# A change to a kernel

A Trainium2 kernel in raw Bass. Each change is traced through the code before it is run; then its result is given, and at the end why.

## The inputs

From the reference program:

~~~python
kernel_name = 'mk_vit_tower_cls_d2_tok_img1024_r4_108501'
~~~

The reference program's inputs, by name, type and shape:

~~~text
x: float32 [8, 1, 512, 256]
cls_tok: float32 [1, 1, 256]
L0_tok_w_qkv: float32 [768, 256]
L0_tok_b_qkv: float32 [768]
L0_tok_w_out: float32 [256, 256]
L0_tok_b_out: float32 [256]
L0_attn_W_alpha_w: float32 [256, 256]
L0_attn_W_alpha_b: float32 [256]
L0_attn_W_B_w: float32 [256, 256]
L0_attn_W_B_b: float32 [256]
L0_attn_W_C_w: float32 [256, 256]
L0_attn_W_C_b: float32 [256]
L0_attn_D_param: float32 [256]
L0_attn_ln_w: float32 [256]
L0_attn_ln_b: float32 [256]
L0_ffn_w1: float32 [1024, 256]
L0_ffn_conv_w: float32 [1024, 1, 3]
L0_ffn_conv_b: float32 [1024]
L0_ffn_w2: float32 [256, 1024]
L1_attn_W_in: float32 [1024, 256]
L1_attn_conv_w: float32 [512, 1, 4]
L1_attn_conv_b: float32 [512]
L1_attn_A_log: float32 [512, 16]
L1_attn_W_dt: float32 [512, 64]
L1_attn_b_dt: float32 [512]
L1_attn_W_B: float32 [16, 256]
L1_attn_W_C: float32 [16, 256]
L1_attn_W_out: float32 [256, 512]
L1_ffn_w_gate: float32 [1024, 256]
L1_ffn_w_up: float32 [1024, 256]
L1_ffn_w_down: float32 [256, 1024]
~~~

## The kernel

This version passes the check below. Parts that the changes do not touch are left out, as marked.

~~~python
from contextlib import ExitStack
import numpy as np
import concourse.bass as bass
from concourse import mybir
F32 = mybir.dt.float32
BF16 = mybir.dt.bfloat16
ALU = mybir.AluOpType
ACT = mybir.ActivationFunctionType
AX_X = mybir.AxisListType.X
RADD = bass.bass_isa.ReduceOp.add
B, S, D = 8, 512, 256
T = S + 1
P = 128
KT = D // P
H, HD = 16, 16
HG = 4
NG = H // HG
QT = S // P
HID = 1024
HT = HID // P
DI, NS, DTR = 512, 16, 64
DT = DI // P
PAIR = 2
# ... lines 24 to 26 left out
ROUND = 1.5 * 2.0 ** 23
SPLIT = T // 2 + 1
# ... lines 29 to 31 left out
KROWS = ROWS_MAX + 3
# ... lines 33 to 36 left out
for _name, _k in (("bq", 2), ("bk", 2), ("bo", 2), ("lnw", 2), ("lnb", 2), ("ba", 2), ("bB", 2), ("bC", 2),
                  ("Dp", 2), ("cls", 2), ("cw", 3 * HT), ("cb", HT), ("mw", 4 * DT), ("mb", DT), ("bdt", DT),
                  ("alog", DT * NS)):
    VEC[_name] = _n
    _n += _k
NVEC = _n
SETUP_POOL = 6
SETUP_DVE = 6 + 5 + 2 + 15 + 1
# ... lines 45 to 50 stand in the diff
Q_STEPS = (3, 3, 4, 5)
GU_ORDER = ["G0", "G1"] + [n for c in range(HT - 2) for n in (f"G{c + 2}", f"U{c}")] + [f"U{HT - 2}", f"U{HT - 1}"]
def plan_fills():
    order = []
    def each(*names):
        for p in range(PAIR):
            order.extend((n, p) for n in names)
    def ln(q):
# ... lines 59 to 66 stand in the diff
    each("a0", "a1", "u0", "u1")
# ... lines 68 to 74 stand in the diff
    each(*[f"d{c}" for c in range(DT)])
# ... lines 76 to 81 stand in the diff
    each(*GU_ORDER)
    quantiser(3)
    each("y0", "y1")
# ... lines 85 to 91 stand in the diff
LAG_ST, LAG_PV = 6, 10
M_TILE = 1
STEPS = HEADS + LAG_PV
O_STEP = LAG_PV + H + 3
TAIL_DVE = 2
TAIL_ORDER = (2, 0, 3, 1)
# ... lines 98 to 109 left out
UNITS = {k: i for i, k in enumerate(plan_units())}
def build(nc, x, w, scratch, out):
    with ExitStack() as ctx:
        def sb(name, shape, dt=F32):
            return ctx.enter_context(nc.sbuf_tensor(name, shape, dt))
        signals = []
        def signal(name):
            signals.append(ctx.enter_context(nc.semaphore(name)))
            return signals[-1]
# ... lines 119 to 136 left out
        ident = sb("ident", [P, P])
# ... lines 138 to 143 left out
        onorm = sb("onorm", [P, NG, S])
# ... lines 145 to 148 left out
        big = sb("big", [P, 2 * (2 * HT * T + 16)])
        mid = sb("mid", [P, PAIR * 4 * DT * T])
        probs = big[:, 0:2 * HG * QT * S].rearrange("p (b j k q) -> p b j k q", b=2, j=HG, k=QT)
        qkf = big[:, 0:PAIR * 4 * S].rearrange("p (b t q) -> p b t q", b=PAIR, t=4)
        mb = mid[:, 0:H * S].bitcast(BF16)
        q_stack = mb[:, 0:H * S].rearrange("p (h q) -> p h q", h=H)
        k_stack = mb[:, H * S:2 * H * S].rearrange("p (h q) -> p h q", h=H)
        vaug = mid[:, H * S:H * S + PAIR * QT * H * 32].rearrange("p (b k h e) -> p b k h e", b=PAIR, k=QT, h=H)
        o_ = H * S + PAIR * QT * H * 32
# ... lines 158 to 167 stand in the diff
        def big_sq(p):
            o = p * 2 * W8 + KT * T
            return big[:, o:o + KT * T].rearrange("p (c t) -> p c t", c=KT)
        def big4(p, n):
            o = p * 2 * W8 + 2 * KT * T + n * DT * T
            return big[:, o:o + DT * T].rearrange("p (c t) -> p c t", c=DT)
        def mid2(p, n):
            o = p * 4 * DT * T + n * KT * T
            return mid[:, o:o + KT * T].rearrange("p (c t) -> p c t", c=KT)
        def mid1(p, n):
            o = p * 4 * DT * T + n * T
            return mid[:, o:o + T]
        def mid4(p, n):
            o = p * 4 * DT * T + n * DT * T
            return mid[:, o:o + DT * T].rearrange("p (c t) -> p c t", c=DT)
# ... lines 183 to 188 stand in the diff
            return big[:, o:o + W4].rearrange("p (c t) -> p c t", c=DT)
        def c_row(i):
            o = 5 * W4 + (i % 2) * S
            return big[:, o:o + S]
        def b_row(i):
            o = 5 * W4 + 2 * S + (i % 2) * S
            return big[:, o:o + S]
# ... lines 196 to 198 left out
        def slot(name, p, rows=P):
            s, _ = FILLS[name, p]
            o = s * 2 * BANK + BANK - SPLIT
            return psum[0:rows, o:o + T]
        def flat_slot(name, p):
            s, _ = FILLS[name, p]
            return psum[:, s * 2 * BANK:s * 2 * BANK + BANK]
        def chunk(name, p, c):
            s, _ = FILLS[name, p]
# ... lines 208 to 223 left out
        pe_done, act_done, dve_done, pool_done = (
            ctx.enter_context(nc.semaphore(f"{n}_done")) for n in ("pe", "act", "dve", "pool"))
# ... lines 226 to 233 left out
        full = [signal(f"slot{k}_full") for k in range(4)]
# ... lines 235 to 240 left out
        unit_full = signal("unit_full")
# ... lines 242 to 265 left out
        rows_copied = signal("rows_copied")
        q_scale = signal("q_scale")
        q_scaled = signal("q_scaled")
        pool_scaled = signal("pool_scaled")
        q_first = signal("q_first")
        q_ready = signal("q_ready")
        f_copied = signal("f_copied")
        f_pool = signal("f_pool")
        f_dve = signal("f_dve")
        f_mid = signal("f_mid")
        f_tap1 = signal("f_tap1")
        f_tap2 = signal("f_tap2")
        f_silu = signal("f_silu")
# ... lines 279 to 306 left out
        hc_ready = signal("hc_ready")
        y_summed = signal("y_summed")
        gated = signal("gated")
        h3_ready = signal("h3_ready")
        g_copied = signal("g_copied")
        g_pool = signal("g_pool")
# ... lines 313 to 318 stand in the diff
                 (wz, "wz"), (wbc, "wbc"), (wout, "wout")]
        n_plain = len(plain) + 3
        def col(name, k=0):
            return vec[:, VEC[name] + k:VEC[name] + k + 1]
        def q_of(q, p):
            return q * PAIR + p + 1
# ... lines 325 to 332 left out
        readers = {}
        for p in range(PAIR):
# ... lines 335 to 339 left out
            for q in range(4):
                readers[f"T{q}", p] = (token_max, 2 * q_of(q, p))
                readers[f"I{q}", p] = (rows_copied, 2 * q_of(q, p) - 1)
                readers[f"S{q}", p] = (rows_copied, 2 * q_of(q, p))
            for c in range(2):
                readers[f"v{c}", p] = (v_ready, 2 * p + c + 1)
                readers[f"a{c}", p] = (alpha_ready, 2 * p + c + 1)
                readers[f"u{c}", p] = (u_ready, 2 * p + c + 1)
                readers[f"c{c}", p] = (h1_part, 2 * p + c + 1)
                readers[f"g{c}", p] = (res_scaled, 2 * p + c + 1)
# ... lines 350 to 355 stand in the diff
            for c in range(DT):
                readers[f"x{c}", p] = (m_tap, 3 * (DT * p + c) + 3)
                readers[f"z{c}", p] = (z_silu, DT * p + c + 1)
                readers[f"d{c}", p] = (sp_pre, DT * p + c + 1)
            readers["bc", p] = (bc_split, 6 * p + 2)
        in_slot = {place: key for key, place in FILLS.items()}
        def wait_full(eng, name, p):
            s, n = FILLS[name, p]
            eng.wait_ge(full[s], n + 1)
        block = ctx.enter_context(nc.Block())
        @block.sync
        def _(sp):
# ... lines 368 to 382 left out
            def turn(i, last):
# ... lines 384 to 417 left out
                if not last:
                    sp.wait_ge(q_ready, 4 * PAIR)
# ... lines 420 to 434 left out
        def _(pe):
# ... lines 436 to 438 left out
            with pe.Fori(0, TURNS) as i:
                pe.wait_ge(turn_start, i + 1)
                pe.nop(nofuse=True)
                def slot_free(name, p):
                    s, n = FILLS[name, p]
                    if n:
                        sig, k = readers[in_slot[s, n - 1]]
                        pe.wait_ge(sig, k)
                def fill(name, p, products, rows=P):
                    slot_free(name, p)
                    o = slot(name, p, rows)
                    for a, b in ((0, SPLIT), (SPLIT, T)):
                        for n, (lhs, rhs) in enumerate(products):
# ... lines 452 to 457 stand in the diff
                            pe.wait_ge(h1_ready, 2 * p + 2)
                        elif q == 3:
                            pe.wait_ge(h_ready, 2 * p + 2)
                        elif q == 4:
                            pe.wait_ge(h3_ready, 2 * p + 2)
                        else:
                            pe.wait_ge(cls_ready, p + 1)
                            pe.wait_ge(unit_free, UNITS["O", p, 1] + 1)
                        fill(f"mean{q}", p, [(mean_w[:, :], stream(p)[:, k]) for k in range(KT)])
                    for p in range(PAIR):
# ... lines 468 to 482 stand in the diff
                            o = slot(f"{name}{q}", p)
                            for c, (t0, n) in enumerate(CHUNKS):
                                mm = nc.tensor.matmul(o[:, t0:t0 + n], tok[0:n, p, which, c:c + 1].broadcast_to([n, P]),
                                                      ident[0:n, 0:n], start=True, stop=True)
                            mm.then_inc(full[FILLS[f"{name}{q}", p][0]], 1)
                for p in range(PAIR):
                    pe.wait_ge(x_in[p], i * 16 + 16)
                    for name, wt, c in (("q0", wq, 0), ("q1", wq, 1), ("k0", wk, 0), ("k1", wk, 1)):
                        slot_free(name, p)
                        for k in range(KT):
                            mm = nc.tensor.matmul(flat_slot(name, p), wt[:, k, c * P:(c + 1) * P], xin[:, p, k],
                                                  start=(k == 0), stop=(k == KT - 1))
                        mm.then_inc(full[FILLS[name, p][0]], 1)
                    for c in range(2):
                        slot_free(f"v{c}", p)
                        o = flat_slot(f"v{c}", p).rearrange("p (t e) -> p t e", t=2)
                        for t in range(2):
                            q0 = (2 * c + t) * P
                            for k in range(KT):
                                mm = nc.tensor.matmul(o[:, t], xin[:, p, k, q0:q0 + P], wv[:, k],
                                                      start=(k == 0), stop=(k == KT - 1))
                        mm.then_inc(full[FILLS[f"v{c}", p][0]], 1)
# ... lines 505 to 507 left out
                def unit_ready(key):
                    if UNITS[key] >= 3:
                        pe.wait_ge(unit_free, UNITS[key] - 2)
# ... lines 511 to 516 left out
                    nc.tensor.matmul(unit(("S", h, t)), q_stack[0:ROWS_MAX, h % H, t * P:(t + 1) * P],
                                                  k_stack[0:ROWS_MAX, h % H, :], start=True, stop=True).then_inc(
                                                      unit_full, 1)
                def shifted(h, t):
# ... lines 521 to 525 left out
                    mm = nc.tensor.matmul(st_unit(v)[:, t % 2], k_stack[0:KROWS, h % H, t * P:(t + 1) * P],
# ... lines 527 to 529 left out
                def values(g, t):
                    if t == 0:
                        pe.wait_ge(probs_ready, 2 * HG * (g + 1))
                        if g:
                            pe.wait_ge(o_copied, g)
                    for j in range(HG):
                        mm = nc.tensor.matmul(pv_bank[32 * j:32 * j + 32, :], vaug[:, g // NG, t, HG * (g % NG) + j],
                                              probs[:, g % 2, j, t], start=(t == 0), stop=(t == QT - 1))
                    if t == QT - 1:
                        mm.then_inc(pv_done, 1)
                def project(p, c):
                    pe.wait_ge(o_normed, NG * (p + 1))
                    unit_ready(("O", p, c))
                    for g in range(NG):
                        mm = nc.tensor.matmul(unit(("O", p, c)), wo[:, g, c * P:(c + 1) * P], onorm[:, g],
                                              start=(g == 0), stop=(g == NG - 1))
                    mm.then_inc(unit_full, 1)
                for s in range(STEPS):
                    for t in range(QT):
# ... lines 549 to 554 left out
                        if t == M_TILE and s % HG == 0 and 0 < s <= HEADS:
                            g = s // HG - 1
                            unit_ready(("M", g))
                            pe.wait_ge(unit_free, UNITS["S", HG * g + HG - 1, QT - 1] + 1)
                            nc.tensor.transpose(unit(("M", g))[0:HG * QT, 0:P], negmax[:, g % 2],
                                                ident[:, :]).then_inc(unit_full, 1)
# ... lines 561 to 564 left out
                pe.wait_ge(unit_free, len(UNITS))
# ... lines 566 to 568 left out
                for p in range(PAIR):
                    pe.wait_ge(affine, 2 * p + 2)
                    for name, wt in (("a", wa), ("u", wB)):
                        for c in range(KT):
                            fill(f"{name}{c}", p, [(wt[:, k, c * P:(c + 1) * P], mid2(p, 1)[:, k]) for k in range(KT)])
                for p in range(PAIR):
                    pe.wait_ge(l0_scanned, p + 1)
                    for c in range(KT):
                        fill(f"c{c}", p, [(wC[:, k, c * P:(c + 1) * P], mid2(p, 5)[:, k]) for k in range(KT)])
# ... lines 578 to 589 stand in the diff
                        fill(f"g{c}", p, [(w2[:, k, c * P:(c + 1) * P], mid_bf(p, 5, HT)[:, k]) for k in range(HT)])
                layer_norm(3, lambda p: hres[:, p])
                for p in range(PAIR):
                    pe.wait_ge(ln_normed, q_of(3, p))
                    for c in range(DT):
                        fill(f"d{c}", p, [(wdt[:, c * P:(c + 1) * P], big_un(p)[0:DTR, 0])])
# ... lines 596 to 621 left out
                def add_y(k):
# ... lines 623 to 626 left out
                    for c in range(DT):
                        mm = nc.tensor.matmul(y_psum[:, c], ident[:, :], st(1, k)[:, c], start=(n == 0),
                                              stop=(n == NS - 1))
                    mm.then_inc(y_summed, 1)
# ... lines 631 to 658 left out
                project(1, 1)
                layer_norm(4, lambda p: hres[:, p])
                token_maxima(2)
                token_rows(2)
                for p in range(PAIR):
                    pe.wait_ge(q_ready, q_of(2, p))
# ... lines 665 to 672 stand in the diff
                        fill(f"y{c}", p, [(wd[:, k, c * P:(c + 1) * P], mid_bf(p, 5, HT)[:, k]) for k in range(HT)])
                for s in range(4):
                    pe.wait_ge(full[s], NFILL[s])
                pe.drain().then_inc(pe_done, 1)
        @block.scalar
        def _(act):
            def run(o, a, func, **kw):
                return nc.scalar.activation(o, a, func, **kw)
# ... lines 681 to 684 left out
            run(aneg[:, :], vec[:, VEC["alog"]:VEC["alog"] + DT * NS], ACT.Exp).then_inc(setup_act, 1)
            act.wait_ge(setup_dve, SETUP_DVE)
            with act.Fori(0, TURNS) as i:
                act.wait_ge(turn_start, i + 1)
                act.nop(nofuse=True)
                def copy_rows(q):
                    for p in range(PAIR):
                        for n, name in enumerate(("I", "S")):
                            wait_full(act, f"{name}{q}", p)
                            run(mid1(p, 8 + n), slot(f"{name}{q}", p), ACT.Copy).then_inc(rows_copied, 1)
                def layer_norm(q):
                    for p in range(PAIR):
# ... lines 697 to 699 left out
                        run(sq, xc, ACT.Square).then_inc(ln_squared, 1)
# ... lines 701 to 705 left out
                def rstd(n, name, row, **kw):
                    for p in range(PAIR):
                        wait_full(act, name, p)
                        run(mid1(p, row), slot(name, p), ACT.Ln, **kw).then_inc(ln_rstd, 1)
# ... lines 710 to 713 left out
                for p in range(PAIR):
                    for c, name in enumerate(("q0", "q1", "k0", "k1")):
                        wait_full(act, name, p)
                        run(parts[p][:, 0, c], flat_slot(name, p), ACT.Identity,
                            bias=col("bq" if c < 2 else "bk", c % 2)).then_inc(qk_high, 1)
# ... lines 719 to 725 left out
                for s in range(LAG_ST, STEPS + 2):
                    h = s - LAG_ST
                    r, k = divmod(s - LAG_PV - HG + 1, HG)
                    for u in range(2):
# ... lines 730 to 738 left out
                        if r >= 0 and k == 0 and u == 1:
# ... lines 740 to 742 left out
                            run(osb[:, :], pv_bank, ACT.Copy).then_inc(o_copied, 1)
                    if r >= 0 and k == 1:
                        act.wait_ge(l_shuffled, r + 1)
                        if r == NG:
                            act.wait_ge(unit_full, UNITS["O", 0, 1] + 1)
                        run(onorm[:, r % NG], lsum[:, :], ACT.Ln).then_inc(l_inverse, 1)
                        act.wait_ge(l_inverse, 2 * r + 1)
                        run(onorm[:, r % NG], onorm[:, r % NG], ACT.Exp, scale=-1.0).then_inc(l_inverse, 1)
                layer_norm(0)
                nc.scalar.preload_act_table(ACT.Sigmoid)
                for p in range(PAIR):
                    act.wait_ge(ln_normed, q_of(0, p))
                    for c in range(KT):
                        run(mid2(p, 1)[:, c], mid2(p, 1)[:, c], ACT.Identity, bias=col("lnb", c),
                                      scale=col("lnw", c)).then_inc(affine, 1)
                act.wait_ge(pads, 4)
                for p in range(PAIR):
                    for c in range(KT):
                        wait_full(act, f"a{c}", p)
                        run(mid2(p, 3)[:, c, 1:T], slot(f"a{c}", p)[:, 1:T], ACT.Sigmoid, bias=col("ba", c)).then_inc(
                            alpha_ready, 1)
                    for c in range(KT):
                        wait_full(act, f"u{c}", p)
                        run(mid2(p, 4)[:, c], slot(f"u{c}", p), ACT.Identity, bias=col("bB", c)).then_inc(u_ready, 1)
                load_ln_exp()
                layer_norm(2)
                nc.scalar.preload_act_table(ACT.Silu)
                copy_rows(0)
                for s in range(PAIR * HT + 5):
                    p, c = divmod(s, HT)
                    if s < PAIR * HT and c in POOL_F:
# ... lines 774 to 789 stand in the diff
                        wait_full(act, f"d{c}", p)
                        run(mid4(p, 2)[:, c], slot(f"d{c}", p), ACT.Identity, bias=col("bdt", c)).then_inc(sp_pre, 1)
                    act.wait_ge(sp_pre, DT * (p + 1))
                    run(mid4(p, 3), mid4(p, 2), ACT.Abs).then_inc(sp_act, 1)
                def first_tap(p, c):
                    wait_full(act, f"x{c}", p)
                    run(mid4(p, 0)[:, c], slot(f"x{c}", p), ACT.Identity, bias=col("mb", c),
                                  scale=col("mw", 4 * c + 3)).then_inc(m_tap0, 1)
                for p in range(PAIR):
                    act.wait_ge(sp_act, p + 1)
                    run(mid4(p, 3), mid4(p, 3), ACT.Exp, scale=-1.0).then_inc(sp_act, 1)
                for p in range(PAIR):
# ... lines 802 to 804 left out
                    run(big4(p, 0), mid4(p, 3), ACT.Ln, bias=1.0).then_inc(sp_act, 1)
                nc.scalar.preload_act_table(ACT.Silu)
                for c in range(DT):
                    first_tap(1, c)
                    act.wait_ge(m_tap, 3 * c + 3)
                    run(mid4(0, 0)[:, c], mid4(0, 0)[:, c], ACT.Silu).then_inc(m_silu, 1)
                for c in range(DT):
                    wait_full(act, f"z{c}", 0)
                    run(mid4(0, 1)[:, c], slot(f"z{c}", 0), ACT.Silu).then_inc(z_silu, 1)
                    act.wait_ge(m_tap, 3 * (DT + c) + 3)
                    run(mid4(1, 0)[:, c], mid4(1, 0)[:, c], ACT.Silu).then_inc(m_silu, 1)
                for c in range(DT):
                    wait_full(act, f"z{c}", 1)
                    run(mid4(1, 1)[:, c], slot(f"z{c}", 1), ACT.Silu).then_inc(z_silu, 1)
                load_ln_exp()
                act.wait_ge(first_full, 1)
                run(first[:, :, :].rearrange("p b r -> p (b r)"), c_psum[:, 0:PAIR * 32], ACT.Copy).then_inc(
# ... lines 822 to 863 left out
        def _(dve):
            V = nc.vector
            def affine2(o, a, s1, s2, op0, op1=ALU.bypass):
                return V.tensor_scalar(o, a, s1, s2, op0, op1)
            def over_channels(row, tiles=KT):
                return row.unsqueeze(1).broadcast_to([P, tiles, T])
# ... lines 870 to 907 left out
            with dve.Fori(0, TURNS) as i:
                dve.wait_ge(turn_start, i + 1)
                dve.nop(nofuse=True)
                def layer_norm(q, stream):
                    xc = [big_un(p) if q == 3 else mid2(p, 0) for p in range(PAIR)]
                    for p in range(PAIR):
                        wait_full(dve, f"mean{q}", p)
                        V.tensor_tensor(xc[p], stream(p), over_channels(slot(f"mean{q}", p)),
                                        ALU.subtract).then_inc(ln_centered, 1)
                    for p in range(PAIR):
                        dve.wait_ge(ln_rstd, 2 * PAIR * q + PAIR + p + 1)
                        o = mid2(p, 1) if q == 0 else xc[p]
                        V.tensor_tensor(o, xc[p], over_channels(mid1(p, 14)), ALU.mult).then_inc(ln_normed, 1)
                    if q == 0:
                        for p in range(PAIR):
                            dve.wait_ge(ln_rstd, 3 * PAIR + p + 1)
                            V.tensor_tensor(xc[p], xc[p], over_channels(mid1(p, 15)), ALU.mult).then_inc(ln_normed, 1)
# ... lines 925 to 927 left out
                def scales(q, p):
                    wait_full(dve, f"T{q}", p)
                    m, step, inv, scale, up = (tok[:, p, k] for k in range(5))
                    n_full = len(CHUNKS) - 1
                    V.tensor_reduce(m[:, 0:n_full], chunk(f"T{q}", p, slice(0, n_full)), AX_X, ALU.max).then_inc(
                        token_max, 1)
                    V.tensor_reduce(m[0:1, n_full:], chunk(f"T{q}", p, n_full)[0:1, :], AX_X, ALU.max).then_inc(
                        token_max, 1)
                    dve.wait_ge(token_max, 2 * q_of(q, p))
                    n = 0
                    def next_step(ins):
                        nonlocal n
                        ins.then_inc(q_scale, 1)
                        n += 1
                        dve.wait_ge(q_scale, q_step(q, p, n))
                    if q == 3:
                        next_step(V.tensor_tensor(m, m, up, ALU.mult))
                    next_step(affine2(step, m, 1e-5, 1.0 / QMAX, ALU.max, ALU.mult))
                    next_step(V.reciprocal(inv, step))
                    if q == 3:
                        next_step(V.tensor_tensor(inv, inv, up, ALU.mult))
                    assert q_step(q, p, n) == q_inverse(q, p)
                    if q == 2:
                        next_step(affine2(up, step, wscale[:, 3:4], None, ALU.mult))
# ... lines 952 to 967 stand in the diff
                        for c in range(KT):
                            wait_full(dve, f"{name}{c}", p)
                            V.tensor_tensor(mid2(p, 2)[:, c], slot(f"{name}{c}", p), mid1(p, 9), ALU.mult).then_inc(
                                res_scaled, 1)
                        for c in range(KT):
                            dve.wait_ge(res_scaled, 2 * PAIR * f + 2 * p + c + 1)
                            V.tensor_tensor(hres[:, p, c], hres[:, p, c], mid2(p, 2)[:, c], ALU.add).then_inc(
# ... lines 975 to 978 left out
                def split_qk(p, c, name):
# ... lines 980 to 982 left out
                    V.scalar_tensor_tensor(out=qkf[:, p, c], in0=flat_slot(name, p),
                                           scalar=col("bq" if c < 2 else "bk", c % 2), in1=hi, op0=ALU.add,
                                           op1=ALU.subtract).then_inc(qk_rest, 1)
# ... lines 986 to 988 left out
                    V.tensor_tensor(lo, qkf[:, p, c], mi, ALU.subtract).then_inc(qk_rest, 1)
                for p in range(PAIR):
                    for c, name in enumerate(("q0", "q1", "k0", "k1")):
                        split_qk(p, c, name)
                    for c in range(2):
                        wait_full(dve, f"v{c}", p)
                        V.tensor_tensor(vaug[:, p, 2 * c:2 * c + 2, :, 0:HD],
                                        flat_slot(f"v{c}", p).rearrange("p (t h e) -> p t h e", t=2, h=H),
                                        bv[:, :].rearrange("p (h e) -> p h e", h=H).unsqueeze(1).broadcast_to(
                                            [P, 2, H, HD]), ALU.add).then_inc(v_ready, 1)
                def take_max(h, t):
                    dve.wait_ge(unit_full, UNITS["S", h, t] + 1)
                    k = h % HG * QT + t
                    if k == 0 and h >= 2 * HG:
                        dve.wait_ge(unit_full, UNITS["M", h // HG - 2] + 1)
                    V.tensor_reduce(negmax[:, h // HG % 2, k:k + 1], unit(("S", h, t)), AX_X, ALU.max,
                                    negate=True).then_inc(unit_free, 1)
                def split_max(g):
                    whole, rest = (unit(("M", g))[0:HG * QT, P * n:P * n + P] for n in range(2))
# ... lines 1008 to 1017 left out
                for s in range(STEPS + 2):
# ... lines 1019 to 1028 left out
                    if s in (O_STEP, O_STEP + 1, STEPS + 1):
                        p = 0 if s <= O_STEP + 1 else 1
                        for c in (range(KT) if p else (s - O_STEP,)):
                            dve.wait_ge(unit_full, UNITS["O", p, c] + 1)
                            affine2(hres[:, p, c, 1:T], unit(("O", p, c)), col("bo", c), None, ALU.add).then_inc(
                                unit_free, 1)
                layer_norm(0, lambda p: hres[:, p])
                for p in range(PAIR):
                    dve.wait_ge(alpha_ready, 2 * p + 2)
                    dve.wait_ge(u_ready, 2 * p + 2)
                    V.tensor_tensor_scan(
                        mid2(p, 5).rearrange("p c t -> p (c t)"), mid2(p, 3).rearrange("p c t -> p (c t)"),
                        mid2(p, 4).rearrange("p c t -> p (c t)"), 0.0, ALU.mult, ALU.add).then_inc(l0_scanned, 1)
                for p in range(PAIR):
                    for c in range(KT):
                        wait_full(dve, f"c{c}", p)
                        V.scalar_tensor_tensor(out=hres[:, p, c], in0=slot(f"c{c}", p), scalar=col("bC", c),
                                                          in1=hres[:, p, c], op0=ALU.add, op1=ALU.add).then_inc(
                                                              h1_part, 1)
                    for c in range(KT):
                        dve.wait_ge(h1_part, 2 * p + c + 1)
                        V.scalar_tensor_tensor(out=hres[:, p, c], in0=mid2(p, 0)[:, c], scalar=col("Dp", c),
                                                           in1=hres[:, p, c], op0=ALU.mult, op1=ALU.add).then_inc(
                                                               h1_ready, 1)
                layer_norm(2, lambda p: hres[:, p])
                for p in range(PAIR):
                    dve.wait_ge(ln_normed, q_of(2, p))
                    absmax(0, p, mid2(p, 0))
# ... lines 1057 to 1063 stand in the diff
                        dve.wait_ge(rows_copied, 2 * q_of(0, p))
# ... lines 1065 to 1091 stand in the diff
                    ps, dst = slot("bc", p, 96), bcp[:, p, 0:T]
                    r1, r2 = big_sq(p)[0:96, 0], big_sq(p)[0:96, 1]
                    wait_full(dve, "bc", p)
                    V.tensor_copy(dst, ps).then_inc(bc_split, 1)
                    dve.wait_ge(bc_split, 6 * p + 1)
                    V.tensor_tensor(r1, ps, dst, ALU.subtract).then_inc(bc_split, 1)
# ... lines 1098 to 1101 left out
                    V.tensor_tensor(r2[64:96], r1[64:96], dst[64:96], ALU.subtract).then_inc(bc_split, 1)
# ... lines 1103 to 1107 left out
                for p in range(PAIR):
                    dve.wait_ge(sp_act, PAIR + p + 1)
                    affine2(big4(p, 1), mid4(p, 3), 1.0, 1.0, ALU.add, ALU.subtract).then_inc(sp_round, 1)
                for p in range(PAIR):
                    for c in range(DT):
# ... lines 1113 to 1115 left out
                        for n in range(1, 4):
                            if n > 1:
                                dve.wait_ge(m_tap, 3 * k + n - 1)
                            V.scalar_tensor_tensor(out=acc[:, n:T], in0=xp[:, 0:T - n], scalar=col("mw", 4 * c + 3 - n),
                                                            in1=acc[:, n:T], op0=ALU.mult, op1=ALU.add).then_inc(
                                                                m_tap, 1)
                for p in range(PAIR):
                    flat = mid4(p, 2).rearrange("p c t -> p (c t)")
                    dve.wait_ge(sp_sum, 2 * p + 2)
                    V.scalar_tensor_tensor(out=flat, in0=flat, scalar=0.0,
                                                       in1=big4(p, 1).rearrange("p c t -> p (c t)"),
                                                       op0=ALU.max, op1=ALU.add).then_inc(dt_ready, 1)
# ... lines 1128 to 1154 left out
                V.tensor_reduce(s0[:, :], bxc0[:, :, :], AX_X, ALU.add).then_inc(first_state, 1)
# ... lines 1156 to 1166 left out
                for k in range(PAIR * NS):
# ... lines 1168 to 1173 left out
                    for c in range(DT):
# ... lines 1175 to 1177 left out
                        V.tensor_tensor_scan(st(0, k)[:, c], a_psum(DT * k + c), st(0, k)[:, c], b0[:, p, n, c:c + 1],
                                             ALU.mult, ALU.add).then_inc(scanned, 1)
                finish_scan()
                for p in range(PAIR):
                    for c in range(KT):
                        wait_full(dve, f"w{c}", p)
                        V.tensor_tensor(hres[:, p, c], hres[:, p, c], slot(f"w{c}", p), ALU.add).then_inc(h3_ready, 1)
                layer_norm(4, lambda p: hres[:, p])
                for p in range(PAIR):
                    dve.wait_ge(ln_normed, q_of(4, p))
                    absmax(2, p, mid2(p, 0))
# ... lines 1189 to 1195 stand in the diff
                        dve.wait_ge(rows_copied, 2 * q_of(2, p))
                        wait_full(dve, f"G{c}", p)
                        V.tensor_tensor(big8(p, 0)[:, c], slot(f"G{c}", p), mid1(p, 9), ALU.mult).then_inc(g_dve, 1)
                    p, c = divmod(s - 3, HT)
                    if p >= 0:
                        wait_full(dve, f"U{c}", p)
# ... lines 1202 to 1216 stand in the diff
        @block.gpsimd
        def _(pool):
            G = nc.gpsimd
            G.memset(ident[:, :], 0.0).then_inc(setup_pool, 1)
            G.memset(sel[:, :], 0.0).then_inc(setup_pool, 1)
            pool.wait_ge(setup_pool, 2)
            G.affine_select(out=ident[:, :], in_=ident[:, :], compare_op=ALU.not_equal, fill=1.0, base=0,
# ... lines 1224 to 1229 left out
            G.partition_all_reduce(wtot[:, :], wsum[:, :], P, RADD).then_inc(setup_pool, 1)
            pool.wait_ge(setup_dve, SETUP_DVE)
            with pool.Fori(0, TURNS) as i:
                pool.wait_ge(turn_start, i + 1)
                pool.nop(nofuse=True)
                G.memset(k_stack[ROWS_MAX:KROWS, :, :], 1.0).then_inc(pads, 1)
                pool.wait_ge(pads, 1)
                G.memset(vaug[:, :, :, :, HD:32].rearrange("p b k h e -> p (b k h) e"), 1.0).then_inc(pads, 1)
                for g in range(NGRP):
                    pool.wait_ge(l_inverse, 2 * g + 2)
                    r = onorm[:, g % NG]
                    G.tensor_tensor(lsum[:, :], lsum[:, :], r, ALU.mult).then_inc(o_steps, 1)
                    pool.wait_ge(o_steps, 3 * g + 1)
                    G.tensor_scalar(lsum[:, :], lsum[:, :], -1.0, 2.0, ALU.mult, ALU.add).then_inc(o_steps, 1)
                    G.tensor_tensor(r, osb[:, :], r, ALU.mult).then_inc(o_steps, 1)
                    pool.wait_ge(o_steps, 3 * g + 3)
                    G.tensor_tensor(r, r, lsum[:, :], ALU.mult).then_inc(o_normed, 1)
                for p in range(PAIR):
# ... lines 1248 to 1253 stand in the diff
                        pool.wait_ge(f_copied, tile_count(POOL_F, p, c))
                        G.tensor_tensor(big8(p, 0)[:, c], big8(p, 0)[:, c], mid1(p, 9), ALU.mult).then_inc(f_pool, 1)
                for p in range(PAIR):
                    pool.wait_ge(rows_copied, 2 * q_of(1, p) - 1)
                    G.tensor_tensor(
                        big8(p, 0)[:, DVE_TILES:], big8(p, 1)[:, DVE_TILES:],
                        mid1(p, 8).unsqueeze(1).broadcast_to([P, HT - DVE_TILES, T]), ALU.mult).then_inc(pool_scaled, 1)
                for p in range(PAIR):
                    e, u1 = mid4(p, 3), big4(p, 1)
                    pool.wait_ge(sp_round, p + 1)
                    G.tensor_tensor(u1, e, u1, ALU.subtract).then_inc(sp_sum, 1)
                    pool.wait_ge(sp_act, 2 * PAIR + p + 1)
                    pool.wait_ge(sp_sum, 2 * p + 1)
                    G.tensor_tensor(u1, big4(p, 0), u1, ALU.add).then_inc(sp_sum, 1)
                for p in range(PAIR):
                    pool.wait_ge(dt_ready, p + 1)
                    pool.wait_ge(m_silu, DT * (p + 1))
                    G.tensor_tensor(mid4(p, 3), mid4(p, 2), mid4(p, 0), ALU.mult).then_inc(dtx_ready, 1)
                def spread_pool(k):
# ... lines 1273 to 1276 left out
                    G.tensor_tensor(st(0, k)[:, m:DT], mid4(k // NS, 3)[:, m:DT, 1:T],
                                    b_row(k).unsqueeze(1).broadcast_to([P, DT - m, S]), ALU.mult).then_inc(b_pool, 1)
# ... lines 1279 to 1281 left out
                for k in range(PAIR * NS - 1):
# ... lines 1283 to 1286 left out
                    G.tensor_tensor(st(1, k), st(0, k), c_row(k).unsqueeze(1).broadcast_to([P, DT, S]), ALU.mult).then_inc(
# ... lines 1288 to 1359 left out
~~~

## The check

Each version is built for the chip and then run in the instruction-level simulator with its race detector on. The run must end, and the outputs must be finite and agree with the reference within bounds. A version can fail by a data race, a semaphore race, a deadlock, NaN or inf, wrong values, a read of memory that it has not written, or a refusal by the build. The simulator fills memory that was never written with NaN and refuses most reads of bytes that still belong to an earlier tile.

## Change 1, to the kernel above

~~~diff
--- before.py
+++ after.py
@@ -45,6 +45,7 @@
 DVE_TILES = 5
 POOL_F = (1, 2, 4, 5, 7)
 POOL_G = (0, 2, 3, 5, 6)
+CONV_LAG = 3
 def tile_count(shared, p, c):
     mine = [k for k in range(HT) if (k in shared) == (c in shared)]
     return p * len(mine) + mine.index(c) + 1
@@ -59,8 +60,11 @@
         each(f"mean{q}")
         each(f"var{q}")
     def quantiser(q):
-        each(f"T{q}")
-        each(f"I{q}", f"S{q}")
+        if q % 2:
+            each(f"T{q}", f"I{q}", f"S{q}")
+        else:
+            each(f"T{q}")
+            each(f"I{q}", f"S{q}")
     for p in range(PAIR):
         order.extend((n, p) for n in ("q0", "q1", "k0", "k1", "v0", "v1"))
     ln(0)
@@ -68,7 +72,11 @@
     each("c0", "c1")
     ln(2)
     quantiser(0)
-    each(*[f"f{c}" for c in range(HT)])
+    for s in range(PAIR * HT + CONV_LAG):
+        if s < PAIR * HT:
+            order.append((f"f{s % HT}", s // HT))
+        if s >= CONV_LAG and (s - CONV_LAG) % HT in POOL_F:
+            order.append((f"v{(s - CONV_LAG) % HT}c", (s - CONV_LAG) // HT))
     quantiser(1)
     each("g0", "g1")
     ln(3)
@@ -76,6 +84,8 @@
     each("bc")
     each(*[f"x{c}" for c in range(DT)])
     each(*[f"z{c}" for c in range(DT)])
+    while len(order) % 4 != 2:
+        order.append(None)
     each("w0", "w1")
     ln(4)
     quantiser(2)
@@ -85,7 +95,8 @@
     return order
 FILLS = {}
 for _i, _f in enumerate(plan_fills()):
-    FILLS[_f] = (_i % 4, _i // 4)
+    if _f:
+        FILLS[_f] = (_i % 4, sum(1 for _s, _ in FILLS.values() if _s == _i % 4))
 NFILL = [sum(1 for s, _ in FILLS.values() if s == k) for k in range(4)]
 NGRP = PAIR * NG
 HEADS = PAIR * H
@@ -158,10 +169,19 @@
         parts = [t[:, o:o + 3 * 2 * S].bitcast(BF16).rearrange("p (c t q) -> p c t q", c=3, t=4)
                  for t, o in ((mid, o_), (big, HG * QT * S))]
         xin = big[:, 2 * HG * QT * S - PAIR * KT * S:2 * HG * QT * S].rearrange("p (b k q) -> p b k q", b=PAIR, k=KT)
-        W8 = HT * T
+        W8 = HT * T + 8
         def big8(p, n):
-            o = p * 2 * W8 + n * W8
-            return big[:, o:o + W8].rearrange("p (c t) -> p c t", c=HT)
+            o = p * 2 * W8 + n * (W8 + 1)
+            if n:
+                return big[:, o:o + HT * T].rearrange("p (c t) -> p c t", c=HT)
+            return big[:, o:o + HT * (T + 1)].rearrange("p (c t) -> p c t", c=HT)[:, :, 1:T + 1]
+        def padded(p, c):
+            o = p * 2 * W8 + c * (T + 1)
+            return big[:, o:o + T + 2]
+        def pad_columns(p):
+            o = p * 2 * W8
+            return big[:, o:o + HT * (T + 1)].rearrange("p (c t) -> p c t", c=HT)[:, :, 0:1], \
+                big[:, o + HT * (T + 1):o + HT * (T + 1) + 1]
         def big_un(p):
             o = p * 2 * W8
             return big[:, o:o + KT * T].rearrange("p (c t) -> p c t", c=KT)
@@ -183,6 +203,9 @@
         def mid_bf(p, n, c):
             o = p * 4 * DT * T + n * KT * T
             return mid[:, o:o + c * T // 2 + c % 2].bitcast(BF16)[:, 0:c * T].rearrange("p (c t) -> p c t", c=c)
+        def tap(c, k):
+            o = 3 * POOL_F.index(c) + k
+            return onorm[:, :, :].rearrange("p g q -> p (g q)")[:, o * P:(o + 1) * P]
         W4 = DT * S
         def st(n, i):
             o = (0, 3)[n] * W4 + i % (3, 2)[n] * W4
@@ -313,6 +336,7 @@
         g_dve = signal("g_dve")
         g_silu = signal("g_silu")
         prod = signal("prod")
+        taps_ready = signal("taps_ready")
         raw_n = KT * HID
         raw_w = [(w1, "w1"), (w2, "w2"), (wg, "wg"), (wu, "wu"), (wd, "wd")]
         plain = [(wq, "wq"), (wk, "wk"), (wv, "wv"), (wo, "wo"), (wa, "wa"), (wB, "wB"), (wC, "wC"), (wx, "wx"),
@@ -350,6 +374,8 @@
                 readers[f"y{c}", p] = (res_scaled, 2 * PAIR + 2 * p + c + 1)
                 readers[f"w{c}", p] = (h3_ready, 2 * p + c + 1)
             for c in range(HT):
+                if c in POOL_F:
+                    readers[f"v{c}c", p] = (f_silu, HT * p + c + 1)
                 readers[f"f{c}", p] = (f_copied if c in POOL_F else f_dve, tile_count(POOL_F, p, c))
                 readers[f"G{c}", p] = (g_copied if c in POOL_G else g_dve, tile_count(POOL_G, p, c))
                 readers[f"U{c}", p] = (prod, HT * p + c + 1)
@@ -452,6 +478,13 @@
                             mm = nc.tensor.matmul(o[:, a:b], lhs, rhs[:, a:b], start=(n == 0),
                                                   stop=(n == len(products) - 1))
                     mm.then_inc(full[FILLS[name, p][0]], 1)
+                def convolve(p, c):
+                    slot_free(f"v{c}c", p)
+                    o, f = slot(f"v{c}c", p), padded(p, c)
+                    for a, b in ((0, SPLIT), (SPLIT, T)):
+                        for k in range(3):
+                            mm = nc.tensor.matmul(o[:, a:b], tap(c, k), f[:, a + k:b + k], start=(k == 0), stop=(k == 2))
+                    mm.then_inc(full[FILLS[f"v{c}c", p][0]], 1)
                 def layer_norm(q, stream):
                     for p in range(PAIR):
                         if q == 2:
@@ -468,15 +501,15 @@
                         pe.wait_ge(ln_squared, ln_of(q, p))
                         sq = big_sq(p) if q == 3 else mid2(p, 2)
                         fill(f"var{q}", p, [(mean_w[:, :], sq[:, k]) for k in range(KT)])
-                def token_maxima(q):
-                    for p in range(PAIR):
+                def token_maxima(q, pairs=range(PAIR)):
+                    for p in pairs:
                         pe.wait_ge(absmax_part, q_of(q, p))
                         slot_free(f"T{q}", p)
                         for c, (t0, n) in enumerate(CHUNKS):
                             mm = nc.tensor.transpose(chunk(f"T{q}", p, c)[0:n, :], mid1(p, 6)[:, t0:t0 + n], ident[:, :])
                         mm.then_inc(full[FILLS[f"T{q}", p][0]], 1)
-                def token_rows(q):
-                    for p in range(PAIR):
+                def token_rows(q, pairs=range(PAIR)):
+                    for p in pairs:
                         for name, which, step in (("I", 2, q_inverse(q, p)), ("S", 3, q_step(q, p, Q_STEPS[q]))):
                             pe.wait_ge(q_scale, step)
                             slot_free(f"{name}{q}", p)
@@ -578,12 +611,21 @@
                 layer_norm(2, lambda p: hres[:, p])
                 token_maxima(0)
                 token_rows(0)
-                for p in range(PAIR):
-                    pe.wait_ge(q_ready, q_of(0, p))
-                    for c in range(HT):
+                for s in range(PAIR * HT + CONV_LAG):
+                    p, c = divmod(s, HT)
+                    if p < PAIR:
+                        if c == 0:
+                            pe.wait_ge(q_ready, q_of(0, p))
                         fill(f"f{c}", p, [(w1[:, k, c * P:(c + 1) * P], mid_bf(p, 1, 2)[:, k]) for k in range(KT)])
-                token_maxima(1)
-                token_rows(1)
+                    p, c = divmod(s - CONV_LAG, HT)
+                    if p >= 0 and c in POOL_F:
+                        if s == CONV_LAG + POOL_F[0]:
+                            pe.wait_ge(taps_ready, 3 * len(POOL_F) + 2 * PAIR)
+                        pe.wait_ge(f_pool, tile_count(POOL_F, p, c))
+                        convolve(p, c)
+                for p in range(PAIR):
+                    token_maxima(1, (p,))
+                    token_rows(1, (p,))
                 for p in range(PAIR):
                     pe.wait_ge(q_ready, q_of(1, p))
                     for c in range(KT):
@@ -665,8 +707,9 @@
                     for name in GU_ORDER:
                         wt, c = (wg if name[0] == "G" else wu), int(name[1])
                         fill(name, p, [(wt[:, k, c * P:(c + 1) * P], mid_bf(p, 1, 2)[:, k]) for k in range(KT)])
-                token_maxima(3)
-                token_rows(3)
+                for p in range(PAIR):
+                    token_maxima(3, (p,))
+                    token_rows(3, (p,))
                 for p in range(PAIR):
                     pe.wait_ge(q_ready, q_of(3, p))
                     for c in range(KT):
@@ -774,16 +817,19 @@
                         wait_full(act, f"f{c}", p)
                         run(big8(p, 0)[:, c], slot(f"f{c}", p), ACT.Copy).then_inc(f_copied, 1)
                     p, c = divmod(s - 2, HT)
-                    if 0 <= p < PAIR:
-                        act.wait_ge(f_pool if c in POOL_F else f_dve, tile_count(POOL_F, p, c))
+                    if 0 <= p < PAIR and c not in POOL_F:
+                        act.wait_ge(f_dve, tile_count(POOL_F, p, c))
                         run(big8(p, 1)[:, c], big8(p, 0)[:, c], ACT.Identity, bias=col("cb", c),
                                      scale=col("cw", 3 * c + 1)).then_inc(f_mid, 1)
                     p, c = divmod(s - 5, HT)
-                    if 0 <= p < PAIR:
-                        act.wait_ge(f_tap2, HT * p + c + 1)
+                    if 0 <= p < PAIR and c in POOL_F:
+                        wait_full(act, f"v{c}c", p)
+                        run(big8(p, 1)[:, c], slot(f"v{c}c", p), ACT.Silu, bias=col("cb", c)).then_inc(f_silu, 1)
+                    elif 0 <= p < PAIR:
+                        act.wait_ge(f_tap2, tile_count(POOL_F, p, c))
                         run(big8(p, 1)[:, c], big8(p, 1)[:, c], ACT.Silu).then_inc(f_silu, 1)
+                copy_rows(1)
                 load_ln_exp()
-                copy_rows(1)
                 layer_norm(3)
                 for p in range(PAIR):
                     for c in range(DT):
@@ -952,16 +998,23 @@
                     k = (0, 1, 2, 4)[q]
                     next_step(affine2(scale, step, wscale[:, k:k + 1], None, ALU.mult))
                     assert n == Q_STEPS[q]
-                def quantise(q, p, a, y, o, tiles):
+                def quantise(q, p, a, y, o):
                     dve.wait_ge(rows_copied, 2 * q_of(q, p) - 1)
-                    n = DVE_TILES if tiles == HT else tiles
-                    V.tensor_tensor(y[:, 0:n], a[:, 0:n], over_channels(mid1(p, 8), n), ALU.mult).then_inc(q_scaled, 1)
+                    V.tensor_tensor(y, a, over_channels(mid1(p, 8), KT), ALU.mult).then_inc(q_scaled, 1)
                     dve.wait_ge(q_scaled, q_of(q, p))
-                    if n < tiles:
-                        affine2(o[:, 0:n], y[:, 0:n], ROUND, ROUND, ALU.add, ALU.subtract).then_inc(q_first, 1)
-                        dve.wait_ge(pool_scaled, PAIR * (q // 2) + p + 1)
-                    rest = slice(n if n < tiles else 0, tiles)
-                    affine2(o[:, rest], y[:, rest], ROUND, ROUND, ALU.add, ALU.subtract).then_inc(q_ready, 1)
+                    affine2(o, y, ROUND, ROUND, ALU.add, ALU.subtract).then_inc(q_ready, 1)
+                def scale_tiles(q, p):
+                    n = DVE_TILES
+                    dve.wait_ge(rows_copied, 2 * q_of(q, p) - 1)
+                    V.tensor_tensor(big8(p, 0)[:, 0:n], big8(p, 1)[:, 0:n], over_channels(mid1(p, 8), n),
+                                    ALU.mult).then_inc(q_scaled, 1)
+                def round_tiles(q, p):
+                    n = DVE_TILES
+                    y, o = big8(p, 0), mid_bf(p, 5, HT)
+                    dve.wait_ge(q_scaled, q_of(q, p))
+                    affine2(o[:, 0:n], y[:, 0:n], ROUND, ROUND, ALU.add, ALU.subtract).then_inc(q_first, 1)
+                    dve.wait_ge(pool_scaled, PAIR * (q // 2) + p + 1)
+                    affine2(o[:, n:HT], y[:, n:HT], ROUND, ROUND, ALU.add, ALU.subtract).then_inc(q_ready, 1)
                 def add_ffn(f, name):
                     for p in range(PAIR):
                         dve.wait_ge(rows_copied, 2 * q_of(2 * f + 1, p))
@@ -1057,7 +1110,7 @@
                 for p in range(PAIR):
                     scales(0, p)
                 for p in range(PAIR):
-                    quantise(0, p, mid2(p, 0), mid2(p, 2), mid_bf(p, 1, 2), KT)
+                    quantise(0, p, mid2(p, 0), mid2(p, 2), mid_bf(p, 1, 2))
                 for s in range(PAIR * HT + 4):
                     p, c = divmod(s, HT)
                     if s < PAIR * HT and c not in POOL_F:
@@ -1065,27 +1118,30 @@
                         wait_full(dve, f"f{c}", p)
                         V.tensor_tensor(big8(p, 0)[:, c], slot(f"f{c}", p), mid1(p, 9), ALU.mult).then_inc(f_dve, 1)
                     p, c = divmod(s - 2, HT)
-                    if 0 <= p < PAIR:
+                    if 0 <= p < PAIR and c not in POOL_F:
                         hd, acc = big8(p, 0)[:, c], big8(p, 1)[:, c]
-                        dve.wait_ge(f_mid, HT * p + c + 1)
+                        dve.wait_ge(f_mid, tile_count(POOL_F, p, c))
                         V.scalar_tensor_tensor(out=acc[:, 1:T], in0=hd[:, 0:T - 1], scalar=col("cw", 3 * c),
                                                          in1=acc[:, 1:T], op0=ALU.mult, op1=ALU.add).then_inc(f_tap1, 1)
                     p, c = divmod(s - 3, HT)
-                    if 0 <= p < PAIR:
+                    if 0 <= p < PAIR and c not in POOL_F:
                         hd, acc = big8(p, 0)[:, c], big8(p, 1)[:, c]
-                        dve.wait_ge(f_tap1, HT * p + c + 1)
+                        dve.wait_ge(f_tap1, tile_count(POOL_F, p, c))
                         V.scalar_tensor_tensor(out=acc[:, 0:T - 1], in0=hd[:, 1:T], scalar=col("cw", 3 * c + 2),
                                                          in1=acc[:, 0:T - 1], op0=ALU.mult, op1=ALU.add).then_inc(
                                                              f_tap2, 1)
-                    if s == HT + 6:
+                    if s == HT + 5:
                         dve.wait_ge(f_silu, HT)
                         absmax(1, 0, big8(0, 1))
+                    if s == HT + 7:
+                        scales(1, 0)
                 dve.wait_ge(f_silu, HT * PAIR)
                 absmax(1, 1, big8(1, 1))
-                for p in range(PAIR):
-                    scales(1, p)
-                for p in range(PAIR):
-                    quantise(1, p, big8(p, 1), big8(p, 0), mid_bf(p, 5, HT), HT)
+                scale_tiles(1, 0)
+                scales(1, 1)
+                round_tiles(1, 0)
+                scale_tiles(1, 1)
+                round_tiles(1, 1)
                 add_ffn(0, "g")
                 layer_norm(3, lambda p: hres[:, p])
                 for p in range(PAIR):
@@ -1189,7 +1245,7 @@
                 for p in range(PAIR):
                     scales(2, p)
                 for p in range(PAIR):
-                    quantise(2, p, mid2(p, 0), mid2(p, 2), mid_bf(p, 1, 2), KT)
+                    quantise(2, p, mid2(p, 0), mid2(p, 2), mid_bf(p, 1, 2))
                 for s in range(PAIR * HT + 3):
                     p, c = divmod(s, HT)
                     if s < PAIR * HT and c not in POOL_G:
@@ -1202,15 +1258,18 @@
                         dve.wait_ge(g_silu, HT * p + c + 1)
                         V.tensor_tensor(big8(p, 1)[:, c], slot(f"U{c}", p), big8(p, 0)[:, c], ALU.mult).then_inc(
                             prod, 1)
-                    if s == HT + 4:
+                    if s == HT + 3:
                         dve.wait_ge(prod, HT)
                         absmax(3, 0, big8(0, 1))
+                    if s == HT + 6:
+                        scales(3, 0)
                 dve.wait_ge(prod, HT * PAIR)
                 absmax(3, 1, big8(1, 1))
-                for p in range(PAIR):
-                    scales(3, p)
-                for p in range(PAIR):
-                    quantise(3, p, big8(p, 1), big8(p, 0), mid_bf(p, 5, HT), HT)
+                scale_tiles(3, 0)
+                scales(3, 1)
+                round_tiles(3, 0)
+                scale_tiles(3, 1)
+                round_tiles(3, 1)
                 add_ffn(1, "y")
                 dve.wait_ge(h_ready, 4 * PAIR)
                 dve.drain().then_inc(dve_done, 1)
@@ -1248,6 +1307,14 @@
                     if p == 0:
                         pool.wait_ge(pv_done, NGRP)
                     G.memset(mid2(p, 3)[:, :, 0:1], 0.0).then_inc(pads, 1)
+                pool.wait_ge(unit_full, UNITS["O", PAIR - 1, 1] + 1)
+                for c in POOL_F:
+                    for k in range(3):
+                        G.tensor_scalar(tap(c, k), ident[:, :], col("cw", 3 * c + k), 0.0, ALU.mult, ALU.add).then_inc(
+                            taps_ready, 1)
+                for p in range(PAIR):
+                    for columns in pad_columns(p):
+                        G.memset(columns, 0.0).then_inc(taps_ready, 1)
                 for p in range(PAIR):
                     pool.wait_ge(rows_copied, 2 * q_of(0, p))
                     for c in POOL_F:
~~~

### Trace

1. The diff, hunk by hunk.
- `CONV_LAG = 3` is new. Plan: quantiser order for odd q, ten `v{c}c` fills mixed with the `f` fills, `None` padding before `w0`, and a per-slot count in `FILLS`.
- `W8` grows to HT*T+8. `big8(p, 0)` gets stride T+1 and pad columns; `padded` and `pad_columns` are new. `tap` matrices live in `onorm`.
- `taps_ready` signal and readers for `v{c}c`.
- PE: `convolve`, per-pair maxima and rows, interleaved conv loop.
- ACT: middle tap only for tiles outside POOL_F, Silu from PSUM for the others, `copy_rows(1)` before the table load.
- DVE: `quantise` split into `scale_tiles` and `round_tiles`; tap waits by `tile_count`; `scales(1, 0)` at s = HT+7, `scales(3, 0)` at s = HT+6, absmax one step earlier.
- Pool: 15 tap builds and 4 pad memsets.

2. Layout of `big`. T = 513, HT = 8, W8 = 4112. `big8(p, 0)` covers o..o+4112 and the last pad is o+4112. `big8(p, 1)` covers o+4113..o+8217, and the pair stride is 8224. For p=1 the end is 16441, inside 2*(8208+16) = 16448. `padded(p, 7)` runs from o+3598 for 515 elements to o+4113. No overlap and no overrun.

3. Convolution arithmetic. Tap k reads `f[:, a + k:b + k]`, which is data t-1+k. The weight is `ident` times `cw[3c+k]`, a diagonal. This matches the old hd[0:T-1] with `3 * c`, the centre with `3 * c + 1` and hd[1:T] with `3 * c + 2`. The halves of 257 and 256 columns sit in separate banks, each with its own start. Bias `cb` moves into the Silu. Values agree.

4. Who writes taps and pads before PE reads them? Fifteen taps of 128 columns fill 1920 of the 2048 in `onorm`. Pool first waits `unit_full` for ("O", 1, 1), whose matmul is the last reader of `onorm` and comes after every probs read. PE waits `taps_ready` for 3*5+4 = 19 at s = 4, before its first conv (c=1), and Pool gives 15+2*2 = 19. Between that point and the `f` tiles nothing in the printed code but the pad memsets touches `big`, so the pads survive. Closed by that wait.

5. Slot plan. Fills before `w0` were 12+4+8+4+4+6+16+6+4+4+8+2+8+8 = 94, which is 2 mod 4. With ten more it is 104, two Nones give 106, again 2 mod 4. The scan's PSUM use against the shifted x and z slots sits in lines left out, so it is not judged. PE issue order follows the plan in the f loop and in both odd quantisers.

6. Can the f loop deadlock? The order is f0 f1 f2 f3 f4 v1c f5 v2c f6 f7 v4c f0' v5c f1' f2' v7c f3' f4' v1c' f5' v2c' f6' f7' v4c' v5c' v7c' T1(0). f7 needs v1c read, at ACT step 6. f0' needs v2c, step 7. f5' needs v7c, step 12. f7' needs v1c', step 14. Each comes before the consumer that waits on the new fill.

7. DVE blocks in `scales(1, 0)` at s = 15 until T1(0) is full. What does PE still need then? v4c' needs f5' copied (ACT 13), and v5c' needs v2c' Silu (ACT 15). v7c' needs f6' read by DVE at s = 14, already past. T1(0) needs f7' copied (ACT 15). ACT up to step 15 needs `f_tap2` only for c=0', from DVE s = 11. So T1(0) arrives, and this early call is live.

8. Counts on that stretch. `f_mid`, `f_tap1` and `f_tap2` rise only for tiles 0, 3, 6, three a pair, as `tile_count` says. `f_silu` rises for all eight. `q_scaled` goes 3, 4 for `scale_tiles(1, 0)` and `(1, 1)`, matching `q_of`. Pool's overwrite of `big8(p, 0)[:, 5:]` follows `rows_copied`, which ACT raises only after every Silu, hence after every conv read. No race found here.

9. The same question for `scales(3, 0)` at `s == HT + 6` = 14. Its first line is `wait_full(dve, f"T{q}", p)`. In the plan `each(*GU_ORDER)` places all 16 fills of p=0, then all 16 of p=1, before `quantiser(3)`. PE likewise fills G and U for both pairs before `token_maxima(3, (p,))`. The p=1 tail is G5 U3 G6 U4 G7 U5 U6 U7, then T3(0). From 106: w, ln(4) and quantiser(2) take 14 fills, so GU is 120..151 and T3(0) is 152 in slot 0.

10. What frees those slots? U7(1), 151, reuses the slot of U4(1), 147. Its reader is (`prod`, HT*1+4+1 = 13). DVE raises `prod` from `divmod(s - 3, HT)`, so U4(1) is handled at s = 15. At s = 14 it has handled U3(1), and `prod` is 12. PE therefore stands at `pe.wait_ge(prod, 13)` before U7(1).
T3(0) itself reuses the slot of G7(1), 148. Tile 7 is outside POOL_G = (0, 2, 3, 5, 6), so its reader is `g_dve`, raised by DVE at s = 15 as well. Either one suffices.

11. Can anything else raise these? DVE's queue is strict FIFO and the wait stands in its stream, so s = 15 is not reached. `prod` is raised only in the shown DVE line, and `full[0]` reaches the count for T3(0) only through PE's T3(0) transposes, behind U7(1). DVE waits for PE and PE waits for DVE. The earlier absmax at s = 11 is harmless: U7(0) was multiplied at s = 10, so `prod` 8 is met.

12. Contrast with step 7: in the conv phase the late slots are freed mostly by ACT, and the one DVE read lies behind s = 15. In the gate phase every U slot is freed by DVE, four of them (U4..U7 of p=1) after s = 14.

13. Weighing. Layout, taps, pads, counts and the f loop hold on the printed lines. The cycle of steps 9 to 11 does not depend on the schedule and occurs in the first turn. The forecast is a hang near the end of the first turn, with DVE in `scales(3, 0)` and PE at the slot wait of U7(1).

Verdict before the run: it deadlocks (chance of passing: 3 in 100).

### Result

The version deadlocked.

~~~text
DeadlockException: Deadlock detected!
simulate(): machine quiescent with 27 timeline(s) still parked — deadlock:
  core 0 I-2185: parked on SemWait { wait: SyncWait { sync_type: semaphore, id: 203, ant_name: Some("prod"), wait_mode: sem_ge_imm, wait_value: Some(13), wait_reg: None }, receive_overhead_ns: 29 }
  core 0 I-3292: parked on SemWait { wait: SyncWait { sync_type: semaphore, id: 201, ant_name: Some("g_dve"), wait_mode: sem_ge_imm, wait_value: Some(6), wait_reg: None }, receive_overhead_ns: 8 }
  core 0 I-4582: parked on SemWait { wait: SyncWait { sync_type: semaphore, id: 113, ant_name: Some("slot0_full"), wait_mode: sem_ge_imm, wait_value: Some(38), wait_reg: None }, receive_overhead_ns: 7 }
[cut]
~~~

## Trying a fix

Steps 9 to 11 found this. `prod` 13 is PE's wait before U7(1); `slot0_full` 38 is DVE's for T3(0). `g_dve` 6 is G7(1), likely ACT's wait. The call must follow iteration 15's reads; `scales(1, 0)` already does.

~~~diff
--- before.py
+++ after.py
@@ -1262,5 +1262,5 @@
                         dve.wait_ge(prod, HT)
                         absmax(3, 0, big8(0, 1))
-                    if s == HT + 6:
+                    if s == HT + 7:
                         scales(3, 0)
                 dve.wait_ge(prod, HT * PAIR)
~~~

At s = 15 DVE first reads G7(1) and U4(1), so `g_dve` reaches 6 and `prod` 13. PE can then fill U7(1) and T3(0) before DVE needs more. I3(0) and S3(0) wait for `prod` 14 and 15, which s = 16 and 17 supply. T3(1) follows U7(1) at s = 18. No count or space changes. The remaining risk is a fault hidden in the last quantiser or at the turn's end, where some ACT and Pool lines are left out. Chance of passing: 87 in 100.

The patched version passed the check.

The run confirms the repair in the simulator, not on a chip. It cures the fault and keeps the early call: DVE enters `scales(3, 0)` one trip later, with three trips of U products still to run, so only that trip of lead is given up. It adds no wait. `scales(1, 0)` needs no mending, since the passing version keeps it at `s == HT + 7`. The try's "likely" for ACT as the waiter rests on left-out lines.

## Why change 1 failed

The rule comes from the code: a wait inside an engine's loop must not need, directly or through other engines, a slot or any other signal that the same engine gives only in a later trip. Before the change both calls of `scales(3, p)` stood after the loop, behind the last U product. A chip would be harmed too: the Trainium skill's page on debugging hangs lists unsatisfiable semaphore waits as a cause (not run on a chip).

The trace in hindsight. The forecast was right. Step 10 decided it, together with step 9, whose index 152 in slot 0 fits the message once the skipped `None` is counted. Both counts that step 10 names appear in the message, but `prod` 13 is the one that stops PE: PE has not reached the slot wait of T3(0), so the `g_dve` 6 in the message is another engine's wait. Step 7's verdict that the first early call is live holds: the patched version keeps that call and passes. Step 5 left the scan's PSUM use open because its lines are left out, and step 4 leans on the printed code alone for the pads; the patched version keeps both and settles them for the simulator.

To carry over. When a wait on another engine's result is moved up into a loop, list the PSUM slots and other signals that engine needs before producing that result, and check that none comes only from a later trip of the waiting engine's own loop.
